# A change to a kernel

A Trainium2 kernel in raw Bass. Each change is traced through the code before it is run; then its result is given, and at the end why.

## The inputs

From the reference program:

~~~python
kernel_name = 'mk_lm_tower_d2_tok_ids256_r4_7c9a2e'
~~~

The reference program's inputs, by name, type and shape:

~~~text
x: int32 [64, 256]
L0_tok_emb_table: float32 [256, 64]
L0_tok_W1: float32 [64, 128]
L0_tok_b1: float32 [64]
L0_tok_W2: float32 [64, 64]
L0_tok_b2: float32 [64]
L0_tok_gamma: float32 [64]
L0_tok_beta: float32 [64]
L0_attn_x_mix: float32 [6, 64]
L0_attn_W_r: float32 [64, 64]
L0_attn_W_k: float32 [64, 64]
L0_attn_W_v: float32 [64, 64]
L0_attn_W_o: float32 [64, 64]
L0_attn_A_w: float32 [64, 64]
L0_attn_B_w: float32 [64, 64]
L0_attn_b_w: float32 [64]
L0_attn_A_a: float32 [64, 64]
L0_attn_B_a: float32 [64, 64]
L0_attn_b_a: float32 [64]
L0_attn_A_g: float32 [64, 128]
L0_attn_B_g: float32 [128, 64]
L0_attn_k_k: float32 [64]
L0_attn_k_a: float32 [64]
L0_attn_r_k: float32 [64]
L0_attn_gn_w: float32 [64]
L0_attn_gn_b: float32 [64]
L0_ffn_gamma: float32 [64]
L0_ffn_beta: float32 [64]
L0_ffn_Wr: float32 [64, 8]
L0_ffn_br: float32 [8]
L0_ffn_W1: float32 [8, 64, 128]
L0_ffn_b1: float32 [8, 128]
L0_ffn_W2: float32 [8, 128, 64]
L0_ffn_b2: float32 [8, 64]
L1_attn_qkv_w: float32 [64, 192]
L1_attn_qkv_b: float32 [192]
L1_attn_proj_w: float32 [64, 64]
L1_attn_proj_b: float32 [64]
L1_ffn_W_gat: float32 [64, 16]
L1_ffn_att_src: float32 [4, 4]
L1_ffn_att_dst: float32 [4, 4]
L1_ffn_b_gat: float32 [16]
L1_ffn_ln_gamma: float32 [16]
L1_ffn_ln_beta: float32 [16]
L1_ffn_W1: float32 [4, 64, 128]
L1_ffn_b1: float32 [4, 128]
L1_ffn_W2: float32 [4, 128, 64]
L1_ffn_b2: float32 [4, 64]
L1_ffn_edge_index: int32 [2, 262144]
~~~

## The kernel

This version passes the check below. Parts that the changes do not touch are left out, as marked.

~~~python
from contextlib import ExitStack
import numpy as np
import concourse.bass as bass
from concourse import mybir
ALU=mybir.AluOpType; ACT=mybir.ActivationFunctionType; AX=mybir.AxisListType
F32=mybir.dt.float32; I32=mybir.dt.int32; U32=mybir.dt.uint32; BF16=mybir.dt.bfloat16
P=128; D=64; M=16384; NT=M//P; EPS=1e-5
HALVES=[(0,slice(0,D)),(1,slice(D,P))]
GI=16
AI=32
T=256; C=64; NC=T//C; LANES=2; ITERS=64//2//LANES
# ... lines 12 to 18 stand in the diff
Y_STEPS=dict(pe=["h0","h1","y0","h2","y1","h3","y2","y3"], act=[f"g{e}" for e in range(4)], dve=["b0","b1"])
NE=262144; EC=NE//P
RC=EC
CW=64; NCH=RC//CW; NB=3; FPC=2
OOB=float(1<<20)
BIG=1e30
ROW=24
KBIAS=0x20000000
LOC=11; XL=7
NV=2*NT; CA=960; NCA=CA//CW; PA=P*CA; CB=RC-CA
PARTS=((0,64),(64,128))
NORMS=(((0,32),(32,64)),((64,96),(96,128)))
ITA=PARTS[0][1]//8; RUNS=((0,ITA),(ITA,ITERS))
SPANS=((0,CA,0,CA),(CA,RC,PA,CB))
STEPS_E=[("late",0)]+[st for k in range(NCA) for st in (("early",k),("late",k+1))]+[("late",k) for k in range(NCA+1,NCH-NCA)]
FFN1_AT=[[] for _ in range(NCH)]
for _i in range(GI): FFN1_AT[STEPS_E.index(("late",_i+1))]=[_i]
class Lane:
    def __init__(self,banks,pe,act,dve,first):
        self.ps=banks; self.pe=pe; self.act=act; self.dve=dve; self.first=first
def merge_at(j,half):
    start=sum(14+i for i in range(1,j))
    return (start+1+(half*(1+j)))%2
def network():
    steps=[("x",1<<b,1<<lv if lv<LOC else 0) for lv in range(1,LOC+1) for b in range(lv-1,-1,-1)]
    for j in range(1,XL+1):
        steps+=[("sign",j,0),("move",2*j-1,0)]+[("x",16<<b,0) for b in range(j-1,-1,-1)]
        steps+=[("move",2*j,0)]+[("x",1<<b,0) for b in range(LOC-1,-1,-1)]
    return steps
PLACES=((2.0,9),(29.0,2),(40.0,5),(53.0,3),(64.0,4),(80.0,1),(92.0,1))
BEFORE_FFN=2
def sort_plan():
    net=[kind for kind,d,up in network()]+["move"]
    at=0; ready=0.0
    def take(now,most):
        nonlocal at,ready
        n=m=0
        while n<most and at<len(net) and now>=ready:
            now+=2.4; n+=1
            if net[at]=="move": ready=now+20.0; m+=1
            at+=1
        return n,m
    rec=[[take(i*100.0+t,most) for t,most in PLACES] for i in range(ITA)]
    t=ITA*100.0+10.0
    pre=[take(t+30.0*k,3) for k in range(BEFORE_FFN)]
    t+=30.0*BEFORE_FFN
    ffn=[[take(t+36.0*k+9.0*q,2) for q in range(4)] for k in range(ITA)]
    left=len(net)-at
    return rec,pre,ffn,left
REC_AT,PRE_AT,FFN_AT,LEFT=sort_plan()
def prog(nc, x, embT_d, w1T_d, tb1_d, w2T_d, rows_d, proj_d, wv_d, ag_d, lora_d, bg_d, wo_d, cols_d,
         gam_d, wr_d, br_d, w1_d, b1_d, w2_d, b2_d, qkv_d, proj1_d, wg_d, att_d, lw1_d, lb1_d, lw2_d, lb2_d, fin_d, edges, out):
    with ExitStack() as ctx:
        sb=lambda n,s,d=F32: ctx.enter_context(nc.sbuf_tensor(n,s,d))
        pt=lambda n,s,d=F32: ctx.enter_context(nc.psum_tensor(n,s,d))
        sem=lambda n: ctx.enter_context(nc.semaphore(n))
        dram=lambda n,s,d=F32: nc.dram_tensor(n,s,d,kind="Internal").ap()
        xTd=dram("xT_d",(32*D,512)); tbl=dram("node_table",(M,ROW)); yd=dram("expert_out",(M,4*D))
        keys_d=dram("sorted_keys",(NE,)); sort_d=dram("sort_exchange",(NE,));
        ep_d=dram("end_positions",(NV*P+1,)); ga_d=dram("early_rows",(PA,ROW)); gd=dram("expert_gates",(4,8,8,512)); ad_e=dram("edge_dst_terms",(NE,4)); sums_d=dram("sums_sorted",(NE,ROW))
        H=sb("h_res",[P,NT,D]); ident=sb("ident",[P,P]); ones_f=sb("ones_f",[P,P])
        A0=0; C0=12164; D0=31620; TOTAL=42300; S0=TOTAL-2*RC
        arena=sb("arena",[P,TOTAL])
        def bump(off,end):
            at=[off]
            def take(shape,dt=F32):
                n=int(np.prod(shape)); n=n if dt!=BF16 else (n+1)//2
                v=arena[:,at[0]:at[0]+n]; at[0]+=n
                assert at[0]<=end,(at[0],end)
                if dt!=F32: v=v.bitcast(dt)
                if len(shape)==2: v=v.rearrange("p (a b) -> p a b",b=shape[1])
                if len(shape)==3: v=v.rearrange("p (a b c) -> p a b c",b=shape[1],c=shape[2])
                return v
            take.at=at
            return take
        PS=[pt(f"bank{k}",[P,512]) for k in range(8)]
        zero_b=sb("zero_b",[P,P],BF16); rowp_f=sb("rowp_f",[P,1]); rowp_i=sb("rowp_i",[P,1],I32); rowbase=sb("rowbase",[P,1])
        sgn_i=sb("sign_bits",[P,8],I32); sgn=sb("signs",[P,8]); sgm=sb("sign_changes",[P,8])
        thr=sb("node_thresholds",[P,NV],I32); pvi=sb("pivot_ints",[P,32],I32); pv=sb("pivot_nodes",[P,32]); pvp=sb("pivot_nodes_row_above",[P,32]); dpv=sb("pivot_steps",[P,32]); dpf=sb("pivot_steps_high_f",[P,32]); dph=sb("pivot_steps_high",[P,32],BF16); dpl=sb("pivot_steps_low",[P,32],BF16); fsh=sb("shifted_firsts",[P,32]); prevk=sb("previous_row_last",[P,2]); klast=sb("early_last_key",[1,1],I32); glim=sb("early_table_count",[1,1],I32); spare=sb("pool_spare",[1,1])
        r1=sb("search_a",[P,NV]); r2=sb("search_b",[P,NV]); idx2=sb("key_block_idx",[P,NV],I32)
        zrow=sb("zero_word",[1,1]); rowk=sb("row_flags",[P,2,8]); rowi=sb("row_ints",[P,2],I32); fidx=sb("first_end_idx",[P,2],I32); didx=sb("first_dst_idx",[P,2],I32)
        sorting=bump(S0,TOTAL); K=[sorting([RC]),sorting([RC])]
        gidx=K[0].bitcast(I32); kd=K[1].bitcast(I32)
# ... lines 102 to 157 left out
        for l in range(LANES):
            B=Lane(PS[4*l:4*l+4],sem(f"pe_step_{l}"),sem(f"act_step_{l}"),sem(f"dve_step_{l}"),1); L.append(B)
            B.ld=sem(f"tokens_loaded_{l}"); B.tk=tks[l]
            B.oneh=lane([4,T+1]).rearrange("p (v h) t -> p v h t",v=2); B.BK=lane([2,4,D]); B.x=B.BK.rearrange("p k c t -> p (k c t)").rearrange("p (h t) -> p h t",h=2); B.h0=lane([4,D]); B.Z1=lane([4,2,D]); z1=B.Z1.rearrange("p c a t -> p (c a t)"); B.th=z1[:,0:T]; B.za=z1[:,T:2*T]
            B.p4=lane([2,4,D]); B.sg=B.p4.rearrange("p k c t -> p (k c t)").rearrange("p (h t) -> p h t",h=2); B.EE=lane([2,4,D]); ee_=B.EE.rearrange("p k c t -> p (k c t)"); B.w=ee_[:,0:T]; B.e2=ee_[:,T:2*T]; B.a=lane([T]); B.cs=lane([T]); B.e1=lane([T])
            B.e3=lane([T]); B.kq=lane([T]); B.U=lane([4,D]); B.kp=B.U.rearrange("p c t -> p (c t)")
            B.rk=lane([T]); B.b0=lane([T]); B.AR=lane([4,2,D]); B.B=lane([T]); B.K=lane([T]); B.V=lane([4,D])
            B.gt=lane([4,D]); B.bon=lane([4]); B.YA=lane([4,2,D]); B.g1=lane([4,2,D])
            B.g2=lane([4,2,D]); B.lo=lane([2,4,D]); B.Z0=lane([4,2,D]); B.pp=B.Z0.rearrange("p c a t -> p (c a t)").rearrange("p (k c t) -> p k c t",k=2,c=4); B.p8=lane([4,D])
            B.dta=lane([4,D]); B.dtb=lane([4,D]); B.E2=lane([4,D])
            B.Wy=lane([4,2,D]); B.W1T=lane([4,D]); B.S=lane([4,D])
            B.O=lane([4,D]); B.oc=lane([4,D]); B.osq=lane([4,D]); B.st=lane([4,4]); B.yT=lane([T])
            B.sq=B.osq.rearrange("p c d -> p (c d)"); B.rn=B.yT; B.cm=B.O.rearrange("p c d -> p (c d)")
        s_w=sem("weights_loaded"); s_c=sem("masks_ready");
        s_t=sem("table_matmul"); s_ta=sem("table_act"); s_tt=sem("table_ready"); s_out=sem("out_stored"); s_z=sem("zeros_ready"); s_g=sem("pool_chain")
        col=lambda n: cols[:,COLS.index(n):COLS.index(n)+1]
        STEPS=dict(pe=PE_STEPS,act=ACT_STEPS,dve=DVE_STEPS)
        def mk(eng,me):
            def wait(l,i,*names):
                for e,st,sm in (("pe",PE_STEPS,L[l].pe),("act",ACT_STEPS,L[l].act),("dve",DVE_STEPS,L[l].dve)):
                    at=[st.index(nm.split(":")[1]) for nm in names if nm.split(":")[0]==e]
# ... lines 179 to 181 left out
        def c4(t): return t.rearrange("p (c t) -> p c t",c=4)
# ... lines 183 to 188 left out
        gw=con2([16]); gatt=con2([2,16]); lw1=con2([4,P]); lb1=con2([4]); lw2=con2([4,D]); lb2=con2([4,D])
# ... lines 190 to 192 left out
        xnp=[rows_at(C0-t0*D,NT,D) for t0,t1 in PARTS]
        sqp=[rows_at(C0+8192-t0*D,NT,D) for t0,t1 in PARTS]
# ... lines 195 to 198 left out
        big=bump(A0,A0+3072); xTp=[rows_at(A0+3072,(t1-t0)//2,P) for t0,t1 in PARTS]
# ... lines 200 to 204 left out
        for l in range(2):
# ... lines 206 to 209 left out
            B.ge,B.mu,B.ad,B.ha=(sem(f"ffn0_{n}_{l}") for n in ("gelu","gated","added","result_added"))
# ... lines 211 to 214 left out
        for B in AL:
            B.xs=take([D]); B.xT=take([P]); B.Q=take([P]); B.K=take([8,D]); B.V=take([2,D]); B.E=take([8,D])
            B.PT=take([4,P]); B.mx=take([8]); B.rs=take([8]); B.o=take([D]); B.oT=take([P])
        GL=lanes("gat",2,4,first=1); take=bump(C0+8192,AX0)
        for B in GL:
# ... lines 220 to 222 left out
        for B in YL:
# ... lines 224 to 227 left out
        def need(eng,B,steps,i,*names,gate=False):
            for e,sm in (("pe",B.pe),("act",B.act),("dve",B.dve)):
                at=[steps[e].index(nm.split(":")[1]) for nm in names if nm.split(":")[0]==e]
# ... lines 231 to 256 left out
        def _(sp):
# ... lines 258 to 269 left out
            def sort_moves(count):
                for _ in range(count):
                    moved[0]+=1; n=moved[0]
                    sp.wait_ge(s_sd,n)
                    if n<=2*XL:
                        k=merge_at((n+1)//2,(n+1)%2)
                        sp.dma_start(sort2,K[k]).then_inc(s_st,16)
                        sp.wait_ge(s_st,16*n)
                        sp.dma_start(K[1-k].rearrange("p (q l) -> p q l",l=16),sortx).then_inc(s_sl,16)
            sort_moves(sum(m for row in REC_AT for _,m in row))
            for l in range(LANES):
                sp.wait_ge(L[l].ld,16*(ITA+1))
                sp.wait_ge(L[l].dve,ITA*len(DVE_STEPS)+1); sp.wait_ge(L[l].pe,ITA*len(PE_STEPS)); sp.wait_ge(L[l].act,ITA*len(ACT_STEPS))
# ... lines 283 to 288 left out
            for dst,src in [(aw[0:D+1],qkv_d),(ap[0:D+1],proj1_d),(gw[0:D],wg_d),(gatt,att_d),(lw1[0:D],lw1_d),(lb1,lb1_d),(lw2,lw2_d),(lb2,lb2_d)]:
# ... lines 290 to 292 left out
            for part,(t0,t1) in enumerate(PARTS):
                k0,k1=t0//8,t1//8; b0,b1=k0//2,k1//2
                if part==0: sort_moves(sum(m for _,m in PRE_AT))
                sp.wait_ge(s_ws,b1)
                for j in range(4): sp.dma_start(gd[j,:,b0:b1,:],gT[32*j:32*j+8,0:b1-b0,:]).then_inc(s_gst[part],16)
                sp.wait_ge(s_xt,k1); sp.wait_ge(s_gst[part],64)
                for k in range(k0,k1):
                    for l,B in enumerate(FL):
                        if k>=2: sp.wait_ge(B.mu,4*(k-1))
# ... lines 302 to 304 left out
                if part==0:
                    sort_moves(2*XL+1-moved[0])
                    sp.dma_start(keys2,K[0]).then_inc(s_ks,16)
# ... lines 308 to 314 left out
                    for c0,c1,p0,n in SPANS:
                        sp.dma_start(K[1][:,c0:c1],keys_d[p0:p0+P*n].rearrange("(p c) -> p c",p=P)).then_inc(s_kr,16)
# ... lines 317 to 375 left out
        def _(pool):
# ... lines 377 to 405 left out
            for l in range(LANES): pool.wait_ge(L[l].dve,ITA*len(DVE_STEPS)+1); pool.wait_ge(L[l].pe,ITA*len(PE_STEPS)); pool.wait_ge(L[l].act,ITA*len(ACT_STEPS))
# ... lines 407 to 431 left out
            for t0,t1 in PARTS:
                ended(pool,GL,G_STEPS,t1//8)
                for h in range(2):
                    for t in range(t0,t1):
# ... lines 436 to 455 left out
        def _(pe):
# ... lines 457 to 467 left out
            def it(i):
                def step(fn):
                    for l in range(LANES):
                        B=L[l]
                        r=fn(l,B,lambda *n: wait(l,i,*n))
                        r.then_inc(B.pe,1)
                def xg(l,B,w):
                    w("dve:oneh")
                    for v in range(2):
                        for a,(_,s) in enumerate(halves): r=mm(B.ps[0][s,:].rearrange("p (h t) -> p h t",h=2),tab[:,v,0:D],B.oneh[:,v,:,1-a:T+1-a],v==0,v==1)
# ... lines 478 to 502 left out
                def gtk(l,B,w):
                    w("dve:sg","dve:ssm")
                    for c in range(4):
                        for h,s in halves:
                            r=mm(B.ps[2][s,T+c*D:T+(c+1)*D],B.sg[:,h,c*D:(c+1)*D],bg[:,:])
# ... lines 508 to 514 left out
                def BKt(l,B,w):
                    w("act:tw","act:ta","dve:B","dve:K")
                    each(lambda c:B.ps[1][:,c*D:(c+1)*D],lambda c:B.B[:,c*D:(c+1)*D],lambda c:idh,l,B)
                    return each(lambda c:B.ps[1][:,T+c*D:T+(c+1)*D],lambda c:B.K[:,c*D:(c+1)*D],lambda c:idh,l,B)
                step(BKt)
                def At(l,B,w):
                    w("act:V","dve:A")
                    return each(lambda c:B.ps[3][:,c*D:(c+1)*D],lambda c:B.AR[:,c,0,:],lambda c:idh,l,B)
                step(At)
                def bon(l,B,w):
                    w("dve:rk","act:Ats")
                    for c in range(4):
                        for h,s in halves:
                            r=mm(B.ps[3][s,T+c:T+c+1],B.rk[s,c*D:(c+1)*D],col("r_k")[s])
                    return r
                step(bon)
                def G1(l,B,w):
                    w("dve:kq","dve:R","dve:rk")
                    return each(lambda c:B.ps[0][:,c*P:(c+1)*P],lambda c:B.B[:,c*D:(c+1)*D],lambda c:B.AR[:,c,:,:].rearrange("p a b -> p (a b)"),l,B)
                step(G1)
                def G2(l,B,w):
                    w("dve:ssm","act:gts")
                    return each(lambda c:B.ps[2][:,c*P:(c+1)*P],lambda c:B.K[:,c*D:(c+1)*D],lambda c:B.AR[:,c,:,:].rearrange("p a b -> p (a b)"),l,B)
                step(G2)
                def Lm(l,B,w):
                    w("act:BKs")
                    return each(lambda c:B.ps[1][:,c*D:(c+1)*D],lambda c:B.AR[:,c,0,:],lambda c:B.B[:,c*D:(c+1)*D],l,B)
                step(Lm)
                def p2(l,B,w):
                    w("dve:g1","dve:l","act:Ats","act:bons")
                    each(lambda c:B.ps[3][:,c*D:(c+1)*D],lambda c:B.g1[:,c,0,:],lambda c:B.lo[:,0,c,:],l,B)
                    return each(lambda c:B.ps[3][:,T+c*D:T+(c+1)*D],lambda c:B.lo[:,0,c,:],lambda c:B.g1[:,c,0,:],l,B)
                step(p2)
                def x2(l,B,w):
                    w("act:p2s","dve:d1")
                    return each(lambda c:B.ps[0][:,c*D:(c+1)*D],lambda c:B.pp[:,0,c,:],lambda c:B.dta[:,c,:],l,B)
                step(x2)
                def p4(l,B,w):
                    w("dve:g2")
# ... lines 554 to 556 left out
                def x4(l,B,w):
                    w("act:p4s","dve:d2")
# ... lines 559 to 564 left out
                def x8(l,B,w):
                    w("act:p8s","dve:d4")
                    return each(lambda c:B.ps[1][:,T+c*D:T+(c+1)*D],lambda c:B.p8[:,c,:],lambda c:B.dta[:,c,:],l,B)
                step(x8)
                def EE(l,B,w):
                    w("dve:d8","act:p2s")
# ... lines 571 to 573 left out
                def MKV(l,B,w):
                    return each(lambda c:B.ps[0][:,c*D:(c+1)*D],lambda c:B.g2[:,c,0,:],lambda c:B.V[:,c,:],l,B)
# ... lines 576 to 585 left out
                def Z1(l,B,w):
                    w("act:Z0s","act:E2s")
                    return each(lambda c:B.ps[1][:,c*P:(c+1)*P],lambda c:B.E2[:,c,:],f2(B.Z0),l,B)
                step(Z1)
                def Wf(l,B,w):
                    w("dve:Z1")
                    return each(lambda c:B.ps[3][:,c*P:(c+1)*P],lambda c:B.EE[:,1,c,:],f2(B.Z1),l,B)
                step(Wf)
                def W1T(l,B,w):
                    w("dve:W")
# ... lines 596 to 598 left out
                for c in range(4):
# ... lines 600 to 615 left out
                    def Oc(l,B,w):
                        if c==3: w("dve:U3")
                        for h,s in halves:
                            o=B.ps[3][s,c*D:(c+1)*D]
                            mm(o,B.g1[s,c,1,:],uu(B,c)[s],True,False)
                            r=mm(o,B.g2[s,c,1,:],B.V[s,c,:],False,c==0)
                            if c: r=mm(o,B.AR[s,c,1,:],B.S[s,c,:],False,True)
                        return r
                    step(Oc)
                def h0(l,B,w):
                    for t in range(4):
                        for v in range(2):
                            r=mm(B.ps[1][:,T+t*D:T+(t+1)*D],B.oneh[:,v,t//2,1+(t%2)*P:1+(t%2)*P+P],tab[:,v,D:2*D],v==0,v==1)
                    return r
                step(h0)
                def yT(l,B,w):
                    w("dve:og")
                    return each(lambda c:B.ps[2][:,T+c*D:T+(c+1)*D],lambda c:B.oc[:,c,:],lambda c:idh,l,B)
# ... lines 634 to 641 left out
            def recurrence(run):
# ... lines 643 to 645 left out
                for l in range(LANES): pe.wait_ge(L[l].dve,i1*len(DVE_STEPS)+1)
# ... lines 647 to 649 left out
            for part,(t0,t1) in enumerate(PARTS):
                xn,xTa=xnp[part],xTp[part]; k0,k1=t0//8,t1//8
# ... lines 652 to 668 left out
                b0,b1=k0//2,k1//2
                pe.wait_ge(s_gw,2*part+2); pe.wait_ge(s_xs,k1)
                for b in range(b0,b1):
                    if b-b0>=4: pe.wait_ge(s_ws,b-3)
                    for k in range(4):
                        for u in range(4):
                            t=8*(2*b+k//2)+2*u+k%2
                            r=mm(PS[(4,5,0,1)[(b-b0)%4]][32*k:32*k+32,u*P:(u+1)*P],wfa[:,t:t+4,:].rearrange("p a b -> p (a b)"),ident[:,:])
# ... lines 677 to 682 left out
                def expert(l,n):
                    B=FL[l]; e=n%8; k=n//8; q=e//2; m=5*k+(0,1,3,4)[q]
                    if e%2==0:
                        if q<2 and k>k0: pe.wait_ge(B.mu,4*k-1+q)
                        if q==2: pe.wait_ge(B.mu,4*k+2)
                        if q==3: pe.wait_ge(B.ha,k) if k>k0 else pe.wait_ge(B.mu,4*k+1)
                    pe.wait_ge(B.ge,n+1)
                    mm(B.ps[2+m%2][HALVES[(e%2)^l][1],:],fw2[:,e,:],B.hT[:,n%2,:]).then_inc(B.y,1)
                def back(l,k):
                    B=FL[l]; m=5*(k+1)+2
                    pe.wait_ge(B.ad,3*k+3); pe.wait_ge(B.mu,4*k+5 if k+1<k1 else 4*k1)
# ... lines 694 to 718 left out
                with pe.Fori(t0//4,t1//4) as i:
                    def step(fn,*names):
                        for B in AL:
                            need(pe,B,A_STEPS,i,*names)
                            fn(B).then_inc(B.pe,1)
# ... lines 724 to 735 left out
                    step(lambda B: mm(B.ps[1][:,:],B.Q,B.K.rearrange("p h j -> p (h j)")),"act:q","dve:kb")
# ... lines 737 to 746 left out
                    step(lambda B: mm(B.ps[0][0:D,0:P],B.o,ident[:,:]),"dve:on")
                    step(lambda B: mm(B.ps[0][:,448:512],B.oT[0:D+1],ap[0:D+1]),"act:oTs")
                ended(pe,AL,A_STEPS,t1//4)
                with pe.Fori(k0,k1) as i:
                    def step(fn,*names):
                        for B in GL:
                            need(pe,B,G_STEPS,i,*names)
                            fn(B).then_inc(B.pe,1)
# ... lines 755 to 758 left out
                    def hg(B):
                        for t in range(4): r=mm(B.ps[1][:,t*16:(t+1)*16],B.xT[0:D,t*P:(t+1)*P],gw[0:D])
# ... lines 761 to 788 left out
        def _(act):
# ... lines 790 to 802 left out
            def it(i):
                def step(fn,*need):
                    for l in range(LANES):
                        wait(l,i,*need)
                        fn(L[l]).then_inc(L[l].act,1)
                for l in range(LANES):
                    wait(l,i,"dve:oneh")
# ... lines 810 to 813 left out
                step(lambda B:A.activation(B.sg[:,:,:],B.ps[2][:,:].rearrange("p (h t) -> p h t",h=2),ACT.Tanh,scale=0.5),"pe:glin")
                step(lambda B:A.activation(B.w[:,:],B.ps[1][:,0:T],ACT.Tanh,scale=0.5,bias=col("b_w2")),"pe:zz")
                step(lambda B:A.activation(B.a[:,:],B.ps[1][:,T:2*T],ACT.Tanh,scale=0.5,bias=col("b_a2")),"pe:zz")
                step(lambda B:A.activation(B.sq[:,:],B.ps[0][:,T:2*T],ACT.Square,scale=col("k_k")),"pe:proj")
                step(lambda B:A.activation(B.e1[:,:],B.cs[:,:],ACT.Exp),"dve:cs")
                step(lambda B:A.activation(B.e2[:,:],B.cm[:,:],ACT.Exp),"dve:cm")
                step(lambda B:A.activation(B.e3[:,:],B.cs[:,:],ACT.Exp,scale=-1.0),"dve:cs")
                step(lambda B:A.activation(B.rn[:,:],B.b0[:,:],ACT.Ln,scale=float(2**30)),"dve:ssm")
                log_and_exp()
                step(lambda B:A.activation(B.rn[:,:],B.rn[:,:],ACT.Exp,scale=-0.5,bias=lnb[:,0:1]),"act:lnk")
                step(lambda B:A.copy(B.V[:,:,:],c4(B.ps[3][:,0:T])),"pe:vtok")
                step(lambda B:A.copy(B.gt[:,:,:],c4(B.ps[2][:,T:2*T])),"pe:gtk")
                step(lambda B:A.copy(B.BK[:,:,:,:],B.ps[1][:,:].rearrange("p (k c t) -> p k c t",k=2,c=4)),"pe:BKt")
                step(lambda B:A.copy(B.YA[:,:,1,:],c4(B.ps[3][:,0:T])),"pe:At")
# ... lines 828 to 830 left out
                step(lambda B:A.copy(B.p8[:,:,:],c4(B.ps[1][:,0:T])),"pe:p8")
                step(lambda B:A.copy(B.EE[:,:,:,:],B.ps[3][:,:].rearrange("p (k c t) -> p k c t",k=2,c=4)),"pe:EE")
                step(lambda B:A.copy(B.YA[:,:,0,:],c4(B.ps[0][:,0:T])),"pe:MKV")
                step(lambda B:A.copy(B.E2[:,:,:],c4(B.ps[0][:,T:2*T])),"pe:E2")
                step(lambda B:A.copy(B.Z0[:,:,:,:],B.ps[2][:,:].rearrange("p (c a t) -> p c a t",a=2,c=4)),"pe:Z0")
                step(lambda B:A.copy(B.W1T[:,:,:],c4(B.ps[0][:,0:T])),"pe:W1T")
                for c in range(3):
                    step(lambda B:A.activation(B.S[:,c+1,:],B.ps[1][:,c*D:(c+1)*D],ACT.Copy,scale=B.e1[:,(c+1)*D-1:(c+1)*D]),f"pe:Sp{c}")
                step(lambda B:A.copy(B.O[:,:,:],c4(B.ps[3][:,0:T])),"pe:O3")
                step(lambda B:A.activation(B.osq[:,:,:],B.oc[:,:,:],ACT.Square),"dve:oc")
                step(lambda B:A.activation(B.st[:,:,2],B.st[:,:,1],ACT.Ln,scale=1.0/D,bias=lnb[:,1:2]),"dve:var")
                step(lambda B:A.activation(B.st[:,:,3],B.st[:,:,2],ACT.Exp,scale=-0.5),"act:lnv")
                step(lambda B:A.copy(B.h0[:,:,:],c4(B.ps[1][:,T:2*T])),"pe:h0")
                step(lambda B:A.copy(B.yT[:,:],B.ps[2][:,T:2*T]),"pe:yT")
            def recurrence(run):
# ... lines 846 to 848 left out
                for l in range(LANES): act.wait_ge(L[l].dve,i1*len(DVE_STEPS)+1)
# ... lines 850 to 863 left out
            for part,(t0,t1) in enumerate(PARTS):
                xn,xTa=xnp[part],xTp[part]; k0,k1=t0//8,t1//8
# ... lines 866 to 885 left out
                with act.Fori(t0//4,t1//4) as i:
                    def step(fn,*names):
                        for l,B in enumerate(AL):
                            need(act,B,A_STEPS,i,*names)
                            fn(B,l).then_inc(B.act,1)
# ... lines 891 to 900 left out
                ended(act,AL,A_STEPS,t1//4)
                norm_act(part)
                def gat(i,first):
                    def step(fn,*names):
                        for l,B in enumerate(GL):
                            need(act,B,G_STEPS,i,*names)
                            fn(B,l).then_inc(B.act,1)
# ... lines 908 to 944 left out
        def _(dve):
# ... lines 946 to 957 left out
            kint=K[1].bitcast(I32)
# ... lines 959 to 963 left out
            V.tensor_scalar(K[0],K[1],sgn[:,0:1],None,ALU.mult).then_inc(s_key,1)
            dve.wait_ge(s_key,1)
            for l in range(LANES):
                V.memset(L[l].oneh[:,:,:,0:1],0.0)
# ... lines 968 to 982 left out
            for q,m in enumerate(["mr","mk","mw","ma"]):
                V.tensor_scalar(wx[:,q,:],raw[:,q,:],col(m),None,ALU.mult)
            V.tensor_scalar(vx,vraw[:,:],col("mv"),None,ALU.mult)
            V.tensor_scalar(cols[:,11:13],cols[:,0:2],0.5,None,ALU.mult)
            V.tensor_scalar(col("nk_a"),col("k_a"),-1.0,1.0,ALU.mult,ALU.add)
            lk(V.tensor_scalar(gx,graw,col("mg"),None,ALU.mult))
            V.tensor_tensor(wx[0:D],raw[0:D],wx[0:D],ALU.subtract)
            V.tensor_tensor(vx[0:D],vraw[0:D],vx[0:D],ALU.subtract)
            lk(V.tensor_tensor(gx[0:D],graw[0:D],gx[0:D],ALU.subtract))
            dve.wait_ge(s_t,2)
            bc=lambda r: rows[:,r,:].unsqueeze(1).broadcast_to((P,2,D))
            h0=tab[:,:,D:2*D]; xl=tab[:,:,0:D]
            lk(V.tensor_tensor(h0,L[0].ps[1][:,0:2*D].rearrange("p (v d) -> p v d",v=2),bc(0),ALU.add))
            def norm(dst,k):
                lk(V.tensor_reduce(tst[:,2:4],h0,AX.X,ALU.add))
                lk(V.tensor_scalar(tst[:,2:4],tst[:,2:4],1.0/D,None,ALU.mult))
                lk(V.tensor_tensor(dst,h0,tst[:,2:4].unsqueeze(2).broadcast_to((P,2,D)),ALU.subtract))
                lk(V.tensor_tensor(tm[:,:,:],dst,dst,ALU.mult))
                lk(V.tensor_reduce(tst[:,2:4],tm[:,:,:],AX.X,ALU.add))
                V.tensor_scalar(tst[:,2:4],tst[:,2:4],1.0/D,EPS,ALU.mult,ALU.add).then_inc(s_tv,1)
                dve.wait_ge(s_ta,3+2*k)
                lk(V.tensor_tensor(dst,dst,tst[:,0:2].unsqueeze(2).broadcast_to((P,2,D)),ALU.mult))
            norm(h0,0)
            lk(V.tensor_tensor(h0,h0,bc(1),ALU.mult))
            lk(V.tensor_tensor(h0,h0,bc(2),ALU.add))
            norm(xl,1)
            V.tensor_copy(tst[:,0:1],ip[:,0:1]).then_inc(L[0].dve,1)
            V.tensor_copy(tst[:,1:2],ip[:,0:1]).then_inc(L[1].dve,1)
            V.tensor_copy(tst[:,2:3],ip[:,0:1]).then_inc(s_tt,1)
            wait=mk(dve,"dve")
            r4=lambda t,k: t.unsqueeze(1).broadcast_to((P,4)+tuple(t.shape[1:]))
            s4=lambda t: t.unsqueeze(2).broadcast_to((P,4,D))
            NET=network(); at=[0]; hold=[0.0]; src=[0];
            thf=thr[:,:].bitcast(F32)
            def exchange(d,up):
                x,y=K[src[0]],K[1-src[0]]
                if not up:
                    x,y=(t.rearrange("p (b w d) -> p b w d",w=2,d=d) for t in (x,y))
                    V.tensor_tensor(y[:,:,0,:],x[:,:,0,:],x[:,:,1,:],ALU.min)
                    lk(V.tensor_tensor(y[:,:,1,:],x[:,:,0,:],x[:,:,1,:],ALU.max))
                else:
                    x,y=(t.rearrange("p (g u b w d) -> p g u b w d",u=2,b=up//(2*d),w=2,d=d) for t in (x,y))
                    for u in range(2):
                        V.tensor_tensor(y[:,:,u,:,0,:],x[:,:,u,:,0,:],x[:,:,u,:,1,:],ALU.max if u else ALU.min)
                        last=V.tensor_tensor(y[:,:,u,:,1,:],x[:,:,u,:,0,:],x[:,:,u,:,1,:],ALU.min if u else ALU.max)
                    lk(last)
            def below(t0,n,w,keys,c,out):
                lk(V.tensor_tensor(c,keys,thf[:,t0:t0+n].unsqueeze(2).broadcast_to((P,n,w)),ALU.is_le))
                lk(V.tensor_reduce(out[:,t0:t0+n],c,AX.X,ALU.add))
            def sort_step():
                k=at[0]; at[0]+=1
                if k<len(NET):
                    kind,d,up=NET[k]
                    if kind=="x":
                        if NET[k-1][0]=="move": dve.wait_ge(s_sl,16*NET[k-1][1])
                        exchange(d,up); src[0]=1-src[0]
                    elif kind=="sign":
                        lk(V.tensor_scalar(K[1-src[0]],K[src[0]],sgm[:,d:d+1],None,ALU.mult)); src[0]=1-src[0]
                    else:
                        assert src[0]==merge_at((d+1)//2,(d+1)%2)
                        V.tensor_copy(rowbase[:,:],rowp_f[:,:]).then_inc(s_sd,1)
                        src[0]=1-src[0]
                elif k==len(NET):
                    assert src[0]==0
                    lk(V.tensor_scalar(pvi[:,:],K[0].bitcast(I32).rearrange("p (j k) -> p j k",k=64)[:,:,0],14,2*M-1,ALU.logical_shift_right,ALU.bitwise_and))
                    lk(V.tensor_copy(pv[:,:],pvi[:,:]))
                    V.tensor_copy(rowbase[:,:],rowp_f[:,:]).then_inc(s_sd,1)
            def steps_of(place):
                for _ in range(place[0]): sort_step()
            dve.wait_ge(s_key,1)
            def it(i):
                def burst(k):
                    if i<ITA: steps_of(REC_AT[i][k])
                def step(fn,*need):
                    for l in range(LANES):
                        wait(l,i,*need)
                        fn(L[l],l).then_inc(L[l].dve,1)
                def oneh(B,l):
                    dve.wait_ge(B.ld,16*i+16)
                    V.tensor_scalar(B.oneh[:,0,:,1:T+1],B.tk.rearrange("p (h t) -> p h t",h=2),ip[:,0:1],None,ALU.is_equal)
                    return V.tensor_scalar(B.oneh[:,1,:,1:T+1],B.tk.rearrange("p (h t) -> p h t",h=2),ip[:,1:2],None,ALU.is_equal)
                step(oneh); burst(0)
                step(lambda B,l:V.tensor_scalar(B.sg[:,:,:],B.sg[:,:,:],0.5,0.5,ALU.mult,ALU.add),"act:sgt")
                step(lambda B,l:V.tensor_scalar(B.w[:,:],B.w[:,:],DECAY/2,DECAY/2,ALU.mult,ALU.add),"act:tw")
                step(lambda B,l:V.tensor_tensor_scan(B.cs[:,:],flag[:,:],B.w[:,:],0.0,ALU.mult,ALU.add),"dve:w")
                step(lambda B,l:V.tensor_tensor(B.cm[:,:],B.cs[:,:],B.w[:,:],ALU.subtract),"dve:cs")
# ... lines 1069 to 1083 stand in the diff
                step(lambda B,l:V.tensor_tensor(B.lo[:,0,:,:],c4(B.ps[1][:,0:T]),r4(ml[:,0,:],0),ALU.mult),"pe:L")
                step(lambda B,l:V.tensor_tensor(B.lo[:,1,:,:],c4(B.ps[1][:,0:T]),r4(ml[:,1,:],0),ALU.mult))
                step(lambda B,l:V.tensor_tensor(B.dta[:,:,:],B.g1[:,:,0,:],r4(i64[:,:],0),ALU.add),"dve:g1")
                step(lambda B,l:V.tensor_tensor(B.dtb[:,:,:],c4(B.ps[0][:,0:T]),B.dta[:,:,:],ALU.add),"pe:x2","dve:d1"); burst(3)
                step(lambda B,l:V.tensor_tensor(B.dta[:,:,:],c4(B.ps[0][:,T:2*T]),B.dtb[:,:,:],ALU.add),"pe:x4","dve:d2")
                step(lambda B,l:V.tensor_tensor(B.dtb[:,:,:],c4(B.ps[1][:,T:2*T]),B.dta[:,:,:],ALU.add),"pe:x8","dve:d4"); burst(4)
                step(lambda B,l:V.tensor_tensor(B.Z1[:,:,:,:],v3(B.ps[1][:,:]),B.Z0[:,:,:,:],ALU.add),"pe:Z1")
                step(lambda B,l:V.tensor_tensor(B.Wy[:,:,:,:],v3(B.ps[3][:,:]),B.Z1[:,:,:,:],ALU.add),"pe:W","dve:Z1")
                for c in range(1,4):
                    step(lambda B,l:V.tensor_tensor(B.U[:,c,:],B.ps[2][:,c*D:(c+1)*D],B.Wy[:,c,0,:],ALU.add),f"pe:U{c}","dve:W")
                step(lambda B,l:V.tensor_reduce(B.st[:,:,0],B.O[:,:,:],AX.X,ALU.add),"act:Os")
                def oc(B,l):
                    return V.scalar_tensor_tensor(out=B.oc[:,:,:],in0=s4(B.st[:,:,0]),scalar=-1.0/D,in1=B.O[:,:,:],op0=ALU.mult,op1=ALU.add)
                step(oc,"dve:mu")
                def var(B,l):
                    return V.tensor_reduce(B.st[:,:,1],B.osq[:,:,:],AX.X,ALU.add)
                step(var,"act:osq"); burst(5)
                step(lambda B,l:V.tensor_tensor(B.oc[:,:,:],B.oc[:,:,:],s4(B.st[:,:,3]),ALU.mult),"act:rstd")
                step(lambda B,l:V.tensor_tensor(B.oc[:,:,:],B.oc[:,:,:],r4(rows[:,3,:],0),ALU.mult),"dve:on")
                step(lambda B,l:V.tensor_tensor(B.oc[:,:,:],B.oc[:,:,:],r4(rows[:,4,:],0),ALU.add),"dve:gw")
                step(lambda B,l:V.tensor_tensor(B.O[:,:,:],B.V[:,:,:],s4(B.bon[:,:]),ALU.mult),"act:bons")
                step(lambda B,l:V.tensor_tensor(B.oc[:,:,:],B.oc[:,:,:],B.O[:,:,:],ALU.add),"dve:gb","dve:bv")
                step(lambda B,l:V.tensor_tensor(B.oc[:,:,:],B.oc[:,:,:],B.gt[:,:,:],ALU.mult),"dve:ob"); burst(6)
                step(lambda B,l:V.tensor_tensor(H[:,bass.ds((i*LANES+l)*4,4),:].rearrange("p (h t) d -> p h t d",t=2),B.ps[0][:,T:2*T].rearrange("p (t h d) -> p h t d",t=2,h=2),B.h0[:,:,:].rearrange("p (h t) d -> p h t d",t=2),ALU.add),"pe:wo","act:h0s")
            def recurrence(run,each=lambda i: None):
                i0,i1=RUNS[run]
                if run:
                    for l in range(LANES): lk(V.memset(L[l].oneh[:,:,:,0:1],0.0))
                for i in range(i0,i1):
                    it(i); each(i)
                for l in range(LANES):
                    dve.wait_ge(L[l].ld,16*(i1+1))
                    dve.wait_ge(L[l].pe,i1*len(PE_STEPS)); dve.wait_ge(L[l].act,i1*len(ACT_STEPS)); dve.wait_ge(L[l].dve,i1*len(DVE_STEPS)+1)
            recurrence(0)
            lk(V.memset(eps[:,:],EPS))
            dve.wait_ge(s_mc,1)
            lk(V.tensor_copy(iot[:,:],iot_i[:,:]))
            lk(V.tensor_scalar(iom4[:,:],iot[:,0:4],-8.0,None,ALU.add))
            nl=[0]; nb=[0]; nx=[0]
            def norm(part,src,dst,each=None):
                sq=sqp[part]
                for a,b in NORMS[part]:
                    h=slice(a,b); row=lambda k: lst[:,k,h].unsqueeze(2).broadcast_to((P,b-a,D))
                    lk(V.tensor_reduce(lst[:,0,h],src[:,h,:],AX.X,ALU.add))
                    V.scalar_tensor_tensor(out=dst[:,h,:],in0=row(0),scalar=-1.0/D,in1=src[:,h,:],op0=ALU.mult,op1=ALU.add).then_inc(s_la,1)
                    nl[0]+=1; nb[0]+=1; dve.wait_ge(s_la,nl[0]); dve.wait_ge(s_lb,nb[0])
                    V.tensor_reduce(lst[:,1,h],sq[:,h,:],AX.X,ALU.add).then_inc(s_la,1)
                    nl[0]+=1; nb[0]+=1; dve.wait_ge(s_lb,nb[0])
                    last=V.tensor_tensor(dst[:,h,:],dst[:,h,:],row(3),ALU.mult)
                    if each is None: lk(last)
                    else: last.then_inc(each,1); nx[0]+=1; dve.wait_ge(each,nx[0])
            b4=lambda t: t.unsqueeze(1).broadcast_to((P,4)+tuple(t.shape[1:]))
            def pivots_counted(b):
                ts=slice(16*b,16*b+16); v=PS[b%8][:,:].rearrange("p (t k) -> p t k",k=32)
                dve.wait_ge(s_sm,2*b+2)
                lk(V.tensor_tensor(cnt,v[:,:,1:32],startp[:,ts].unsqueeze(2).broadcast_to((P,16,31)),ALU.is_le))
                lk(V.tensor_reduce(r2[:,ts],cnt,AX.X,ALU.add))
                V.scalar_tensor_tensor(out=r1[:,ts],in0=v[:,:,0],scalar=32.0,in1=r2[:,ts],op0=ALU.mult,op1=ALU.add).then_inc(s_sq,1)
            def pivots():
                dve.wait_ge(s_ks,32)
                V.memset(dpv[:,0:1],1.0)
                lk(V.tensor_tensor(dpv[:,1:32],pv[:,1:32],pvp[:,1:32],ALU.subtract))
                lk(V.tensor_copy(pvi[:,:],dpv[:,:]))
                lk(V.tensor_scalar(pvi[:,:],pvi[:,:],0x7F00,None,ALU.bitwise_and))
                lk(V.tensor_copy(dpf[:,:],pvi[:,:]))
                V.tensor_copy(dph[:,:],dpf[:,:])
                V.tensor_tensor(dpl[:,:],dpv[:,:],dpf[:,:],ALU.subtract)
                for c in range(32): last=V.tensor_scalar(fsh[:,c:c+1],pv[:,0:1],-1024.0*c,None,ALU.add)
                lk(last)
                dve.wait_ge(s_mc,2)
                for c in range(32):
                    if c>=2: dve.wait_ge(s_sm,c-1)
                    V.tensor_scalar(stp[c%2],iov,fsh[:,c:c+1],None,ALU.is_ge).then_inc(s_sp,1)
                    if c%2 and c>=5: pivots_counted((c-5)//2)
                for b in (14,15): pivots_counted(b)
                dve.wait_ge(s_sq,16)
                lk(V.tensor_scalar(r1[:,:],r1[:,:],-32.0,0.0,ALU.add,ALU.max))
                V.tensor_copy(idx2[:,:],r1[:,:]).then_inc(s_i2,1)
            def keys_apart():
                dve.wait_ge(s_kr,32); dve.wait_ge(s_fr,48)
# ... lines 1164 to 1216 left out
            for part,(t0,t1) in enumerate(PARTS):
                xn,xTa=xnp[part],xTp[part]; k0,k1=t0//8,t1//8
# ... lines 1219 to 1224 left out
                V.memset(wfa[:,t0:t1+4,:],0.0)
# ... lines 1226 to 1253 left out
                for k in range(k0,k1):
                    for q in range(4):
# ... lines 1256 to 1258 left out
                        for l,B in enumerate(FL):
# ... lines 1260 to 1265 left out
                            V.scalar_tensor_tensor(out=B.tm[:,q%2,:] if q else B.acc[:,k%2,:],in0=B.ps[2+m%2][:,:],scalar=fb2[l][:,q:q+1],in1=B.G[:,k%2,q,:],op0=ALU.add,op1=ALU.mult).then_inc(B.mu,1)
                        if q:
                            for l,B in enumerate(FL):
                                dve.wait_ge(B.mu,4*k+q+1)
# ... lines 1270 to 1292 left out
                for i in range(t0//4,t1//4):
                    if part==0 and i in (4,6,9,11,13,15): search_round()
                    if part: row_edges(i-t0//4)
                    def step(fn,*names):
                        for l,B in enumerate(AL):
                            need(dve,B,A_STEPS,i,*names)
                            fn(B,l).then_inc(B.dve,1)
                    step(lambda B,l:V.tensor_tensor(B.K,B.ps[0][:,P+D:2*P].unsqueeze(1).broadcast_to((P,8,D)),h8(hmask),ALU.mult),"act:q")
# ... lines 1301 to 1313 left out
                ended(dve,AL,A_STEPS,t1//4)
# ... lines 1315 to 1320 left out
                    def step(fn,*names):
                        for l,B in enumerate(GL):
                            need(dve,B,G_STEPS,i,*names)
                            if not names[1:]: dve.wait_ge(B.dve,i*len(G_STEPS["dve"])+1)
                            fn(B,l).then_inc(B.dve,1)
# ... lines 1326 to 1345 left out
            for n_,(kind,j) in enumerate(STEPS_E):
                for i in FFN1_AT[n_]: bias1(i)
                ea=kind=="early"; c0=j*CW if ea else CA+j*CW; cs=slice(c0,c0+CW)
                R=late_b[j%2] if ea else rch[:,j%NB,:,:]
# ... lines 1350 to 1354 left out
                for f in range(4):
                    last=V.tensor_tensor_scan(adx[:,cs,f],cont[:,cs],adx[:,cs,f],0.0 if j==0 else adx[:,c0-1,f:f+1],ALU.mult,ALU.add)
# ... lines 1357 to 1360 left out
                lk(V.tensor_tensor(ee,R[:,:,16:20],adx[:,cs,:],ALU.add))
                lk(V.scalar_tensor_tensor(out=ee,in0=ee,scalar=0.2,in1=ee,op0=ALU.mult,op1=ALU.max))
                for f in range(4):
                    last=V.tensor_tensor_scan(mm_[:,1:CW+1,f],neg[:,cs],ee[:,:,f],cin[:,20+f:21+f],ALU.add,ALU.max)
                lk(last)
                V.tensor_tensor(xe[:,1],ee,mm_[:,1:CW+1,:],ALU.subtract)
                lk(V.tensor_tensor(xe[:,0],mm_[:,0:CW,:],neg[:,cs].unsqueeze(2).broadcast_to((P,CW,4)),ALU.add))
                V.tensor_tensor(xe[:,0],xe[:,0],mm_[:,1:CW+1,:],ALU.subtract).then_inc(s_xa,1)
                dve.wait_ge(s_xd,n_+1)
                h4=R[:,:,0:16].rearrange("p c (g e) -> p c g e",g=4)
                V.tensor_copy(R[:,:,16:20],xe[:,1])
                V.tensor_copy(R[:,:,20:24],mm_[:,1:CW+1,:])
                lk(V.tensor_tensor(h4,h4,xe[:,1].unsqueeze(3).broadcast_to((P,CW,4,4)),ALU.mult))
                for f in range(20):
                    last=V.tensor_tensor_scan(R[:,:,f],xe[:,0,:,head(f)],R[:,:,f],cin[:,f:f+1],ALU.mult,ALU.add)
                lk(last)
                V.tensor_copy(cout,R[:,CW-1,:]).then_inc(s_sum,1)
# ... lines 1378 to 1478 left out
_NAMES="x embT w1T tb1 w2T rows proj wv ag lora bg wo cols gam wr br w1 b1 w2 b2 qkv proj1 wg att lw1 lb1 lw2 lb2 fin edges".split()
def kernel(**q):
# ... lines 1481 to 1491 left out
    ins=dict(x=_np.concatenate([a['x'],_np.zeros((4,256),a['x'].dtype)]),embT=tok['emb_table'].T,w1T=tok['W1'][:,:64].T,tb1=c(tok['b1']),w2T=tok['W2'].T,
# ... lines 1493 to 1495 left out
        cols=_np.concatenate([two(c(g[n])) for n in ('b_w','b_a','k_k','k_a','r_k')]+[two(c(g['x_mix'][j])) for j in (0,1,2,3,4,5)],1),
# ... lines 1497 to 1510 left out
~~~

## The check

Each version is built for the chip and then run in the instruction-level simulator with its race detector on. The run must end, and the outputs must be finite and agree with the reference within bounds. A version can fail by a data race, a semaphore race, a deadlock, NaN or inf, wrong values, a read of memory that it has not written, or a refusal by the build. The simulator fills memory that was never written with NaN and refuses most reads of bytes that still belong to an earlier tile.

## Change 1, to the kernel above

~~~diff
--- before.py
+++ after.py
@@ -12,7 +12,7 @@
 DECAY=-0.6065306597126334
 PE_STEPS="xg proj glin zz ss vtok gtk BKt At bon G1 G2 L p2 x2 p4 x4 p8 x8 EE MKV E2 Z0 Z1 W W1T Sp0 O0 U1 Sp1 O1 U2 Sp2 O2 U3 O3 h0 yT wo".split()
 ACT_STEPS="xs th za sgt tw ta sq e1 e2 e3 lnk rn V gts BKs Ats bons p2s p4s p8s EEs MKVs E2s Z0s W1Ts S1 S2 S3 Os osq lnv rstd h0s yTs".split()
-DVE_STEPS="oneh sg w cs cm a kq ssm kn A R b0 B t1 kp K rk g1 g2 l o d1 d2 d4 d8 Z1 W U1 U2 U3 mu oc var on gw gb bv ob og h".split()
+DVE_STEPS="oneh sg w cs cm a kq ssm R t1 kp K rk kn A b0 B g1 g2 l o d1 d2 d4 d8 Z1 W U1 U2 U3 mu oc var on gw gb bv ob og h".split()
 COLS="b_w b_a k_k k_a r_k mr mw mk mv ma mg b_w2 b_a2 nk_a".split()
 A_STEPS=dict(pe="xT qkv sc PT pv oT pj".split(), act="xs xTs q ex PTs oTs".split(), dve="kb vb mx sb sm rc on h".split())
 G_STEPS=dict(pe="xT hg".split(), act="xs xTs hgs".split(), dve="ms rs md rd".split())
@@ -1069,15 +1069,15 @@
                 step(lambda B,l:V.tensor_scalar(B.a[:,:],B.a[:,:],0.5,0.5,ALU.mult,ALU.add),"act:ta")
                 step(lambda B,l:V.tensor_scalar(B.kq[:,:],B.ps[0][:,T:2*T],col("k_k"),None,ALU.mult),"act:sq")
                 step(lambda B,l:V.tensor_scalar(B.b0[:,:],B.ps[2][:,0:T],1e-24,None,ALU.max),"pe:ss"); burst(1)
+                step(lambda B,l:V.tensor_tensor(B.AR[:,:,1,:],c4(B.ps[0][:,0:T]),c4(B.e1),ALU.mult),"act:e1")
+                step(lambda B,l:V.tensor_scalar(B.kp[:,:],B.a[:,:],col("k_a"),col("nk_a"),ALU.mult,ALU.add),"dve:a")
+                step(lambda B,l:V.tensor_tensor(B.kp[:,:],B.ps[0][:,T:2*T],B.kp[:,:],ALU.mult),"dve:t1")
+                step(lambda B,l:V.tensor_tensor(B.K[:,:],B.kp[:,:],B.e3[:,:],ALU.mult),"dve:kp","act:e3")
+                step(lambda B,l:V.tensor_tensor(B.rk[:,:],B.ps[0][:,0:T],B.kp[:,:],ALU.mult))
                 step(lambda B,l:V.tensor_tensor(B.kq[:,:],B.kq[:,:],B.rn[:,:],ALU.mult),"act:rn","dve:kq")
                 step(lambda B,l:V.scalar_tensor_tensor(out=B.AR[:,:,0,:],in0=c4(B.kq),scalar=-1.0,in1=c4(B.e2),op0=ALU.mult,op1=ALU.mult),"dve:kn","act:e2")
-                step(lambda B,l:V.tensor_tensor(B.AR[:,:,1,:],c4(B.ps[0][:,0:T]),c4(B.e1),ALU.mult),"act:e1")
                 step(lambda B,l:V.tensor_tensor(B.b0[:,:],B.kq[:,:],B.a[:,:],ALU.mult),"act:lnk","dve:a")
-                step(lambda B,l:V.tensor_tensor(B.B[:,:],B.b0[:,:],B.e3[:,:],ALU.mult),"act:e3","dve:b0")
-                step(lambda B,l:V.tensor_scalar(B.kp[:,:],B.a[:,:],col("k_a"),col("nk_a"),ALU.mult,ALU.add))
-                step(lambda B,l:V.tensor_tensor(B.kp[:,:],B.ps[0][:,T:2*T],B.kp[:,:],ALU.mult),"dve:t1")
-                step(lambda B,l:V.tensor_tensor(B.K[:,:],B.kp[:,:],B.e3[:,:],ALU.mult),"dve:kp")
-                step(lambda B,l:V.tensor_tensor(B.rk[:,:],B.ps[0][:,0:T],B.kp[:,:],ALU.mult)); burst(2)
+                step(lambda B,l:V.tensor_tensor(B.B[:,:],B.b0[:,:],B.e3[:,:],ALU.mult),"dve:b0"); burst(2)
                 v3=lambda t: t.rearrange("p (c a t) -> p c a t",a=2,c=4)
                 step(lambda B,l:V.tensor_tensor(B.g1[:,:,:,:],v3(B.ps[0][:,:]),r4(mg1[:,:,:],0),ALU.mult),"pe:G1")
                 step(lambda B,l:V.tensor_tensor(B.g2[:,:,:,:],v3(B.ps[2][:,:]),r4(mg2[:,:,:],0),ALU.mult),"pe:G2")
~~~

### Trace

1. Hunks. Hunk 1 permutes nine names in `DVE_STEPS`: `kn A R b0 B t1 kp K rk` becomes `R t1 kp K rk kn A b0 B`. Hunk 2 moves the matching calls in `it(i)` on the Vector queue. It adds "dve:a" to t1 and "act:e3" to K, drops "act:e3" from B, and moves `burst(2)` from after rk to after B. Buffers: AR, kp, K, rk, kq, b0, B, and reads of bank ps[0]. No semaphore, shape or allocation is new.

2. Does the name list still match the calls? The calls after `cm` run a, kq, ssm, R (AR[..1..]), t1, kp, K, rk, kn, A (AR[..0..]), b0, B, g1. The list reads `a kq ssm R t1 kp K rk kn A b0 B g1`. Nine names for nine steps, so the length and the totals `i*len(DVE_STEPS)+1` are unchanged for the first, middle and last trips.

3. Operands produced by other Vector steps. The Trainium skill says the drain does not make a same-engine read-after-write safe, so each needs a wait. t1 reads a and now waits "dve:a". kp waits "dve:t1", K waits "dve:kp", and rk follows K on the same queue, so kp is complete for it. kn reads kq and rn and waits "act:rn","dve:kq". A waits "dve:kn". b0 reads kq, covered by A's wait, and a. B waits "dve:b0". Every link is present.

4. Operands from ScalarE. R reads e1 and waits "act:e1". K reads e3 under "act:e3". B reads e3 with no wait of its own, but K's wait stands earlier in the same queue for the same lane. A reads e2 under "act:e2". b0 overwrites what Ln reads, and "act:lnk" holds it. No operand is left bare.

5. R, t1, kp, K and rk used to run after the wait on act:rn. What did that wait protect besides rn? ACT steps between e3 and rn are lnk and rn, touching of the lane's buffers b0 and rn only. The moved five write AR half 1, kp, K and rk. `B.kp` is a view of U, and U is read by PE in U/O/S work of the previous trip. kq waits act:sq, which waits pe:proj of this trip, so all PE steps of trip i-1 have completed. The same argument covers AR, K and rk. In trip 0 there are no earlier readers.

6. Bank ps[0]. R, kp and rk read it. ACT's last read before them is sq, passed by kq's wait. PE's proj is complete by that same chain, and the next printed PE writer is G1. The printed PE work between (gtk in ps[2], BKt in ps[1], At and bon in ps[3]) uses other banks. Lines 478 to 502 and 508 to 514 are partly unseen.

7. G1 waits "dve:kq","dve:R","dve:rk", whose maximum was rk, formerly last of the nine. Now rk is fifth, before A and B, and G1 reads AR half 0 and B. Is that a race? PE ran BKt earlier with "dve:B","dve:K" on the same lane. B is now the ninth, so PE has already seen all nine complete. That closes G1, as well as G2 (K, AR) and Lm (AR half 0, B).

8. This needs `wait` to take the largest index rather than the last name; lines 179 to 181 are left out. If the last name counted, BKt would wait only for K, now before B. The printed `w("act:Z0s","act:E2s")` puts the later step first, and Z1 reads Z0, so the passing code depends on a maximum or on every name being waited for. The BKt wait then covers B.

9. At waits "dve:A", a true name for its operand. bon waits "dve:rk", which now fires earlier, but its operand is exactly rk, and its bank ps[3] is held by "act:Ats". Neither breaks.

10. Cycles. DVE kn needs act:rn; ACT lnk needs dve:ssm, which precedes every moved step. ACT e1 and e3 need dve:cs, e2 needs dve:cm. PE BKt needs dve:B, and ACT V and gts need vtok and gtk, earlier on PE. No printed wait points forward. Each lane's semaphore is raised in queue order, with lane 0 then lane 1 per step.

11. `burst(2)` still follows the ninth step and precedes g1, so the sequence of sort steps and SP's move counts are identical. Arithmetic is the same: each formula keeps its operands, and the in-place kq product happens after kq and before A and b0, as before. Values do not change.

12. Weighing: the riskiest access is G1's read of `B.B` and AR half 0 with a wait that no longer names a late enough step. It is closed by `w("act:tw","act:ta","dve:B","dve:K")` earlier on PE. The residue is the unseen wait body and unseen PE/ACT lines. The forecast is a pass.

Verdict before the run: it passes the check (chance of passing: 92 in 100).

### Result

The version passed the check. It also gave the right result on a Trainium2 chip.

## Why change 1 passed

A near version failed with a data race:

~~~text
RaceCondition: Single-core race (core 0)
READ(arena) without proper synchronization with prior op WRITE(arena) which is DVE instruction #805, but this READ is only synchronized with DVE instructions through #802.
Prior Instruction I-17400 : DVE TensorScalarPtr wait:S[act_step_0]>=176 out=[dt.float32@arena_set+3332:[[42300, 128], [1, 256]]] in=[dt.float32@arena_set+3332:[[42300, 128], [1, 256]], 0.5, 0.5] op0=AluOpType.mult reverse0=False op1=AluOpType.add reverse1=False apply_transpose=False is_tensor_scalar_addr=False is_scalar_tensor_tensor=False is_tensor_tensor_scan=False negate_second_output=False  update:S[dve_step_0]++1
[cut]
~~~

From that version to this one:

~~~diff
--- before.py
+++ after.py
@@ -1071,5 +1071,5 @@
                 step(lambda B,l:V.tensor_scalar(B.b0[:,:],B.ps[2][:,0:T],1e-24,None,ALU.max),"pe:ss"); burst(1)
                 step(lambda B,l:V.tensor_tensor(B.AR[:,:,1,:],c4(B.ps[0][:,0:T]),c4(B.e1),ALU.mult),"act:e1")
-                step(lambda B,l:V.tensor_scalar(B.kp[:,:],B.a[:,:],col("k_a"),col("nk_a"),ALU.mult,ALU.add))
+                step(lambda B,l:V.tensor_scalar(B.kp[:,:],B.a[:,:],col("k_a"),col("nk_a"),ALU.mult,ALU.add),"dve:a")
                 step(lambda B,l:V.tensor_tensor(B.kp[:,:],B.ps[0][:,T:2*T],B.kp[:,:],ALU.mult),"dve:t1")
                 step(lambda B,l:V.tensor_tensor(B.K[:,:],B.kp[:,:],B.e3[:,:],ALU.mult),"dve:kp","act:e3")
~~~

Before the change, t1 (`B.kp` from `B.a`) had no wait of its own. It was protected by waits of steps earlier on the Vector queue: kn waits "dve:kq", which lies past a, and b0 waits "dve:a". The change moves t1 ahead of kn, A, b0 and B, so that cover is lost. In the new order only kq, ssm, R and the sort steps of `burst(1)`, where it has any, stand between the write of `B.a` and its read, and R waits "act:e1", which reaches back only to "dve:cs". The added "dve:a" on t1 restores the order.

The near version is the same code without that name. Its message gives the prior write as a DVE multiply-add by 0.5 and 0.5, in place over 256 elements: the `B.a` step. It is DVE instruction #805, and the read is synchronized only through #802. The reader's instruction is cut; the one differing line is t1, and it reads `B.a`.

The deciding rule is in the Trainium skill's Vector page and the message: queue order on the Vector engine does not make a read-after-write safe. The other moved reads keep their cover: K takes "act:e3" and stands before B, and G1 reads `B.B` after BKt waited "dve:B".

The trace in hindsight. The forecast was right. Step 3 decided it: it names the drain rule and notes that t1 reads a and "now waits "dve:a"", which is exactly what the near version lacks. Step 4 covers the dropped "act:e3" of B, and step 7 covers the weakened wait of G1. Step 8 rested on an inference about the left-out body of `wait`, drawn from `w("act:Z0s","act:E2s")`; the pass is consistent with it. Step 6 left unseen PE lines open, and the simulator pass found no conflict there; the chip run gave the right result. Step 12 ranked G1's read as riskiest, while the near run shows t1's read of `B.a` as the place that breaks.

To carry over. When Vector steps are reordered, list for each moved step every operand whose wait was only inherited from an earlier step on the same queue, and check that the wait still comes before the read or is now named on the step itself. Check likewise the steps on other engines that waited for the formerly last name.
